# A change to a kernel

A Trainium2 kernel in raw Bass. Each change is traced through the code before it is run; then its result is given, and at the end why.

## The inputs

From the reference program:

~~~python
kernel_name = 'mk_pixart_seq_d4_seqx_r4_d05e4d'
~~~

The reference program's inputs, by name, type and shape:

~~~text
x: float32 [2, 1024, 256]
ctx_1024: float32 [2, 64, 256]
cond_1024: float32 [2, 256]
L0_xcond_Wq: float32 [256, 256]
L0_xcond_bq: float32 [256]
L0_xcond_Wkv: float32 [256, 512]
L0_xcond_bkv: float32 [512]
L0_xcond_Wp: float32 [256, 256]
L0_xcond_bp: float32 [256]
L0_xcond_Wss_q: float32 [256, 512]
L0_xcond_bss_q: float32 [512]
L0_xcond_Wss_kv: float32 [256, 512]
L0_xcond_bss_kv: float32 [512]
L1_xcond_ln_gamma: float32 [256]
L1_xcond_ln_beta: float32 [256]
L1_xcond_Wq: float32 [256, 256]
L1_xcond_Wk: float32 [256, 256]
L1_xcond_Wv: float32 [256, 256]
L1_xcond_router_W: float32 [768, 3]
L1_xcond_router_b: float32 [3]
L1_xcond_e_w1: float32 [3, 768, 512]
L1_xcond_e_b1: float32 [3, 512]
L1_xcond_e_w2: float32 [3, 512, 256]
L1_xcond_e_b2: float32 [3, 256]
L1_xcond_gate_w1: float32 [768, 256]
L1_xcond_gate_b1: float32 [256]
L1_xcond_gate_w2: float32 [256, 256]
L1_xcond_gate_b2: float32 [256]
L1_xcond_out_w: float32 [256, 256]
L1_xcond_out_b: float32 [256]
L2_xcond_W_mod: float32 [256, 1536]
L2_xcond_b_mod: float32 [1536]
L2_xcond_W_qkv: float32 [256, 768]
L2_xcond_b_qkv: float32 [768]
L2_xcond_W_proj: float32 [256, 256]
L2_xcond_b_proj: float32 [256]
L2_xcond_W_qc: float32 [256, 256]
L2_xcond_b_qc: float32 [256]
L2_xcond_W_kvc: float32 [256, 512]
L2_xcond_b_kvc: float32 [512]
L2_xcond_W_cproj: float32 [256, 256]
L2_xcond_b_cproj: float32 [256]
L2_xcond_W_mlp1: float32 [256, 1024]
L2_xcond_b_mlp1: float32 [1024]
L2_xcond_W_mlp2: float32 [1024, 256]
L2_xcond_b_mlp2: float32 [256]
L3_xcond_w_ada: float32 [256, 2304]
L3_xcond_b_ada: float32 [2304]
L3_xcond_w_qkv: float32 [256, 768]
L3_xcond_b_qkv: float32 [768]
L3_xcond_w_so: float32 [256, 256]
L3_xcond_b_so: float32 [256]
L3_xcond_w_q: float32 [256, 256]
L3_xcond_b_q: float32 [256]
L3_xcond_w_kv: float32 [256, 512]
L3_xcond_b_kv: float32 [512]
L3_xcond_w_co: float32 [256, 256]
L3_xcond_b_co: float32 [256]
L3_xcond_w_m1: float32 [256, 2048]
L3_xcond_b_m1: float32 [2048]
L3_xcond_w_m2: float32 [1024, 256]
L3_xcond_b_m2: float32 [256]
~~~

## The kernel

This version passes the check below. Parts that the changes do not touch are left out, as marked.

~~~python
from contextlib import ExitStack
import numpy as np
import concourse.bass as bass
import concourse.mybir as mybir
F32 = mybir.dt.float32
F32R = mybir.dt.float32r
ALU = mybir.AluOpType
ACT = mybir.ActivationFunctionType
X = mybir.AxisListType.X
P = 128
D = 256
KC = D // P
# ... lines 13 to 15 left out
NB = 2
# ... lines 17 to 21 left out
S = 64
SHIFT = 64
E = 3
RH = 512
MC = E * RH // P
# ... lines 27 to 73 left out
def build(nc, out, g):
    es = ExitStack()
    with es:
# ... lines 77 to 147 left out
        (wq0, wp0, w1, w2, wv2, wg1, wg2, wout, wqk2), e0 = weights(RA, [
            ("wq0", [P, KC, D]), ("wp0", [P, KC, D]), ("w1", [P, E, KC, RH]),
            ("w2", [P, MC, D]), ("wv2", [P, KC, D]), ("wg1", [P, KC, D]), ("wg2", [P, KC, D]), ("wout", [P, KC, D]),
# ... lines 151 to 203 left out
        w2p = [at("w2hi", [P, MC, D], F32R, RC1 + 12 * K1), at("w2lo", [P, MC, D], F32R, RA + 16 * K1)]
# ... lines 205 to 234 left out
        ps = es.enter_context(nc.psum_tensor("ps", [P, 8, 512], F32))
# ... lines 236 to 256 left out
        weight_hi, e_split, hs1_hi, hs1_lo, re_done = (sem(n) for n in ("weight_hi", "e_split", "hs1_hi", "hs1_lo", "re_done"))
# ... lines 258 to 317 left out
        def _(sp):
# ... lines 319 to 355 left out
            for b in range(B):
                sp.wait_ge(w2_done, b * 2 * MC + 2 * MC)
# ... lines 358 to 382 left out
        def _(pe):
# ... lines 384 to 492 left out
            for b in range(B):
                v_ctx, kw = v_ctx2[:, b, :, :, :], kw2[:, b, :, :]
                def keep_busy(bank, times):
                    for _ in range(times):
                        pe.matmul(ps[:, bank, :], filler[:, 0:P], filler[:, :], start=True, stop=True)
# ... lines 498 to 525 left out
                    for c in range(KC):
                        if sources[c + 1] is not None:
                            pe.wait_ge(*sources[c + 1])
                        for t in range(TB):
                            ins = pe.matmul(ps[:, bank + t // 2, t % 2 * D:(t % 2 + 1) * D], src[:, k, c, t * P:(t + 1) * P], w[:, c, :],
                                            start=False, stop=c == KC - 1 and t % 2 == 1)
                            if c == KC - 1 and t % 2:
                                ins.then_inc(y_turned, 1)
                def context_attention(i, norm, col, wq, step, w):
                    t0, h0, u0 = b * T + T // 2 * i, b * 2 * NB + NB * i, b * 2 * N_CU + N_CU * i
                    def token_scores(j):
                        if j % 2:
                            pe.wait_ge(cm_read, t0 + j)
                        for t in range(2 * j, 2 * j + 2):
                            for c in range(KC):
                                for r in range(4):
                                    rows, o = slice(32 * r, 32 * r + 32), t % 2 * D + c * P
                                    ins = pe.matmul(ps[:, 4 * (j // 2) + r, o:o + P], qT[rows, t // TB, c, t % TB * P:(t % TB + 1) * P],
                                                    kpair[rows, c, :, :].rearrange("p h s -> p (h s)"), start=True, stop=True)
                        ins.then_inc(cm_ready, 1)
                    def turn_maxima(k):
                        pe.wait_ge(cm_read, t0 + 2 * (k + 1))
                        for t in range(TB):
                            ins = pe.transpose(ps[:, 6 * k, t * P:(t + 1) * P], mxw[:, TB * k + t, :], ident[:, :])
                        ins.then_inc(cm_turned, 1)
                    def key_scores(u):
                        k, c = u // KC, u % KC
                        if u:
                            pe.wait_ge(cs_exp, 2 * (u0 + u))
                        else:
                            pe.wait_ge(maxT_ready, h0 + 1)
                        for r in range(4):
                            rows = slice(32 * r, 32 * r + 32)
                            pe.matmul(ps[:, r, :], kpair[rows, c, :, :].rearrange("p h s -> p (h s)"), qT[rows, k, c, :], start=True, stop=False)
                        if u == KC:
                            pe.wait_ge(maxT_ready, h0 + NB)
                        for r in range(4):
                            rows = slice(32 * r, 32 * r + 32)
                            ins = pe.matmul(ps[:, r, :], minus_max[rows, c, :], maxT[rows, k, :], start=False, stop=True)
                        ins.then_inc(cs_ready, 1)
                    def sums(u):
                        bank = (4, 6, 4, 0)[u]
                        pe.wait_ge(cs_exp, 2 * (u0 + u) + 2)
                        if u == 0:
                            pe.wait_ge(cm_read, t0 + T // 2)
                        if u == 2:
                            pe.wait_ge(co_ready, u0 + 1)
                        for r in range(4):
                            ins = pe.matmul(ps[32 * r:32 * r + 32, bank + 1, :], ones_pair[:, :], ctxT[:, u % 2, r, :], start=True, stop=True)
                        ins.then_inc(csum_done, 1)
                    def values(u):
                        bank = (4, 6, 4, 0)[u]
                        for r in range(4):
                            ins = pe.matmul(ps[32 * r:32 * r + 32, bank, :], v_ctx[:, i, 4 * (u % KC) + r, :], ctxT[:, u % 2, r, :], start=True, stop=True)
                        ins.then_inc(cpv_done, 1)
                    led = i == 0 and b > 0
                    if not led:
                        if i == 0:
                            pe.wait_ge(set_dve, 14)
                        if i == 1:
                            keep_busy(4, 5)
                        ln(norm, 0)
                        if i == 1:
                            keep_busy(4, 2)
                        if i == 0:
                            pe.wait_ge(wq_ld, 2 * 16)
                        query(i, 0, col, wq)
                        if i == 0:
                            pe.wait_ge(set_act, 7)
                        ln(norm, 1)
                    pe.wait_ge(qT_ready, b * 2 * N_Q + 2 * i + 1)
                    pe.wait_ge(kpair_ready, b * 2 + i + 1)
                    if led:
                        linear(6, wq, 0, hT[:, 1], (hT_ready, b * 2 * N_HT + 2 * (col + 1))).then_inc(q_done, 1)
                        pe.wait_ge(x_final, b * NB)
                        token_scores(0)
                    else:
                        token_scores(0)
                        linear(6, wq, 0, hT[:, 1], (hT_ready, b * 2 * N_HT + 2 * (col + 1))).then_inc(q_done, 1)
                        token_scores(1)
# ... lines 606 to 611 stand in the diff
                    key_scores(0)
                    token_scores(3)
                    key_scores(1)
                    sums(0)
                    turn_maxima(1)
                    values(0)
                    key_scores(2)
                    sums(1)
                    values(1)
                    key_scores(3)
                    sums(2)
                    values(2)
                    sums(3)
                    values(3)
                    row = (R_BP0, R_BCP)[i]
                    projection(row, 0, w, oT, 2, (None, (co_ready, u0 + 2), None))
                    projection(row, 1, w, oT, 4 + 2 * i, ((co_ready, u0 + 3 - i), (co_ready, u0 + 3), (co_ready, u0 + 4)))
                    keep_busy(6 * (1 - i), 5)
                    ln(step + 1, 0, bank=2 * i)
                context_attention(0, 0, 0, wq0, 0, wp0)
                pe.wait_ge(ra_ld, b * N_RA + N_RA)
                n0, j0 = b * 2 * MC, b * 2 * E
                def evidence_scores(k):
                    pe.wait_ge(hT_ready, b * 2 * N_HT + 2 * (2 + k + 1))
                    if k == 1:
                        pe.wait_ge(hs1_hi, b * NB + NB)
                    for t in range(TB):
                        for c in range(KC):
                            ins = pe.matmul(ps[:, 3 + k, t * (S + E):(t + 1) * (S + E)], hT[:, k, c, t * P:(t + 1) * P], kw[:, c, :],
                                            start=c == 0, stop=c == KC - 1)
                    ins.then_inc(p1s_done, 1)
                def gate_tokens(k):
                    for m in range(KC):
                        for c in range(KC):
                            ins = pe.matmul(ps[:, 6 - 4 * k + m, :], wg1[:, c, m * P:(m + 1) * P], hT[:, k, c, :], start=c == 0, stop=False)
                    ins.then_inc(g0_done, 1)
                def turn_evidence(k):
                    pe.wait_ge(p1_ready, b * NB + k + 1)
                    pe.sem_inc(passed, 1)
                    for t in range(TB):
                        ins = pe.transpose(ps[:, 2 + 3 * k, t * P:(t + 1) * P], p1[:, k, t, :, :].rearrange("p a s -> p (a s)"), ident[:, :])
                    ins.then_inc(p1_turned, 1)
                def through_evidence(bank, m, k):
                    pe.matmul(ps[:, bank, :], vw[:, m * P:(m + 1) * P], p1T[:, k, :], start=False, stop=False)
                    return pe.matmul(ps[:, bank, :], vw[0:S, m * P:(m + 1) * P], p1lo[:, k, :], start=False, stop=True)
                def logits(k, tiles=range(TB)):
                    pe.wait_ge(p1T_ready, b * NB + k + 1)
                    if k == 0:
                        pe.wait_ge(vw_ready, b + 1)
                    for t in tiles:
                        rows, cols = slice(t * P, (t + 1) * P), slice(MC * P + D, MC * P + D + E)
                        pe.matmul(ps[:, 2 + 3 * k, t * E:(t + 1) * E], p1T[:, k, rows].bitcast(F32), vw[:, cols].bitcast(F32), start=True, stop=False)
                        ins = pe.matmul(ps[:, 2 + 3 * k, t * E:(t + 1) * E], p1lo[:, k, rows].bitcast(F32), vw[0:S, cols].bitcast(F32), start=False, stop=True)
                        if t == TB - 1:
                            ins.then_inc(lg_done, 1)
                def gate_evidence(k):
                    for m in range(KC):
                        ins = through_evidence(6 - 4 * k + m, MC + m, k)
                    ins.then_inc(g1_done, 1)
                def turn_logits(k):
                    pe.wait_ge(lg_ready, b * NB + k + 1)
                    if k == 1:
                        pe.wait_ge(pbc_ready, j0 + 2)
                    pe.sem_inc(passed, 1)
                    for t in range(TB):
                        ins = pe.transpose(ps[0:E, 3, t * P:(t + 1) * P], lg[:, k, t, :], ident[:, :])
                    ins.then_inc(lg_turned, 1)
                def spread_probability(k, e):
                    pe.wait_ge(pT_made, b * NB + k + 1)
                    if e == 2:
                        pe.wait_ge(pbc_ready, j0 + E * k + 1)
                    elif k == 1:
                        pe.wait_ge(g1_ready, b * NB + 2)
                    pe.matmul(ps[:, 2 + e % 2, :], sel_r[:, e, :], pT[:, 0, :], start=True, stop=False)
                    pe.matmul(ps[:, 2 + e % 2, :], sel_r[:, e, :], pT[:, 1, :], start=False, stop=True).then_inc(pbc_done, 1)
                def gate_out(k):
                    pe.wait_ge(g1_ready, b * NB + k + 1)
                    if k == 0:
                        pe.wait_ge(pbc_ready, j0 + 2 * E)
                    else:
                        pe.wait_ge(gT_ready, b * NB + 1)
                    for m in range(KC):
                        ins = linear(2 + m, wg2, m, g1[k])
                    ins.then_inc(g2_done, 1)
                def routed_out(k):
                    pe.wait_ge(re_done, j0 + E * k + E)
                    if k == 0:
# ... lines 699 to 705 stand in the diff
                    if n >= 2:
                        pe.wait_ge(h1_act, n0 + n - 1)
                    cols = slice(m % 4 * P, (m % 4 + 1) * P)
# ... lines 709 to 714 stand in the diff
                        pe.matmul(ps[:, n % 2, :], w1p[0][:, m // 4, c, cols], hTlo[:, k, c, :], start=False, stop=False)
                def hidden_evidence(n):
                    through_evidence(n % 2, n % MC, n // MC).then_inc(h1_done, 1)
                def expert_out(n):
                    j, m = n // 4, n % MC
                    if n == 0:
                        pe.wait_ge(g1_ready, b * NB + 1)
                    elif n == 4:
                        pe.wait_ge(lg_ready, b * NB + NB)
                    elif n % 4 == 0:
                        pe.wait_ge(re_done, j0 + j - 1)
                    pe.wait_ge(h1_ready, n0 + n + 1)
                    for c in range(KC):
                        for i, (w_, part) in enumerate(((w2p[0], rhi[n % 4][:, :]), (w2p[1], rhi[n % 4][:, :]), (w2p[0], rlo[:, n % 4, :]))):
                            ins = pe.matmul(ps[:, 6 - 2 * (j % 2) + c, :], w_[:, m, c * P:(c + 1) * P], part,
                                            start=n % 4 == 0 and i == 0, stop=n % 4 == 3 and i == 2)
                    ins.then_inc(w2_done, 1)
# ... lines 732 to 763 stand in the diff
                    elif n == 7:
                        turn_logits(1)
                    elif n == 8:
                        pe.wait_ge(pT_made, b * NB + NB)
                        pe.wait_ge(pbc_ready, j0 + E)
                        gate_tokens(1)
                        gate_evidence(1)
                    elif n == 9:
                        spread_probability(1, 0)
                        spread_probability(1, 1)
                    elif n == 10:
                        spread_probability(1, 2)
                    elif n == 11:
                        gate_out(0)
                    elif n == 13:
                        gate_out(1)
                    elif n == 15:
                        routed_out(0)
                    elif n == 17:
                        residual(1, 0, bank=2, whole=True)
                    elif n == 20:
                        ln(2, 0, bank=2)
                def values(k):
                    pe.wait_ge(hT_ready, b * 2 * N_HT + 2 * (4 + k + 1))
                    for t in range(TB):
                        for c in range(KC):
                            ins = pe.matmul(ps[:, 4 * k + 2 + t // 2, t % 2 * D:(t % 2 + 1) * D], hT[:, k, c, t * P:(t + 1) * P],
                                            wv2[:, c, :], start=c == 0, stop=c == KC - 1)
                    ins.then_inc(v_done, 1)
                values(0)
                routed_out(1)
                linear(0, wqk2, 0, hT[:, 0]).then_inc(full_done, 1)
                residual(1, 1)
                pe.wait_ge(v_ready, b * NB + 1)
                linear(2, wqk2, KC, hT[:, 0]).then_inc(full_done, 1)
                keep_busy(6, 9)
                ln(2, 1)
                keep_busy(6, 4)
                uses, keys = [0], [0]
                entry_of = {}
                def take():
                    n = uses[0]
                    uses[0] += 1
                    if n >= 2:
                        pe.wait_ge(ring_read, b * N_RING + n - 1)
                    return 2 * (n % 2)
                def take_key():
                    n = keys[0]
                    keys[0] += 1
                    if n >= 3:
                        pe.wait_ge(st_read, b * N_KEY + n - 2)
                    return 4 + n % 3
                def full_step(j):
                    qk, k, c = j // 2 % 2, j // 4, j % 2
                    ins = pe.matmul(ps[:, 4 + 2 * qk + k, :], wqk2[:, c, (qk * KC + 1) * P:(qk * KC + 2) * P], hT[:, k, c, :], start=c == 0, stop=c == KC - 1)
                    if j in (5, 7):
                        ins.then_inc(full_done, 1)
                def query_scores(p, u):
                    e, t = 1 - u % 2, u // 2
                    r = slice(64 * e, 64 * e + 3 * HD)
                    bank = take()
                    for half in range(2):
                        ins = pe.matmul(ps[:, bank + half, :], qx[r, p % 4, t * P:(t + 1) * P], kx[r, p % 4, half * 512:(half + 1) * 512],
                                        start=True, stop=True)
                    ins.then_inc(ring_ready, 1)
                def turn_maxima(p):
                    bank = take_key()
                    pe.wait_ge(mt_ready, b * NP + p + 1)
                    pe.transpose(ps[0:4 * T, bank, 0:P], mhl[:, p % 2, :, :, :].rearrange("p e i t -> p (e i t)").bitcast(F32), ident[:, :]).then_inc(st_ready, 1)
                def key_scores(p, u, half):
                    kc, e = u // 2, u % 2
                    r = slice(64 * e, 64 * e + KA)
                    bank = take_key()
                    entry_of[2 * T * p + u] = keys[0]
                    pe.matmul(ps[:, bank, :], kx[r, p % 4, kc * P:(kc + 1) * P], qx[r, p % 4, half * 512:(half + 1) * 512],
                              start=True, stop=True).then_inc(st_ready, 1)
                def weigh_values(w, part):
                    p, kc = w // T, w % T
                    pe.wait_ge(st_read, b * N_KEY + entry_of[2 * w + 1])
                    if kc == 0 and part == 0 and p >= 1:
# ... lines 844 to 866 left out
                keep_busy(7, 7)
                for n in range(-LEAD, UNITS):
# ... lines 869 to 880 left out
                    if m >= 4 and n < 4:
                        keep_busy(4 if m < 2 * T else 7, 3 if n < 0 else 1)
# ... lines 883 to 939 left out
                keep_busy(0, 3)
# ... lines 941 to 971 left out
                def window_tokens(u, part):
# ... lines 973 to 985 left out
                    for r in (part, 2 + part):
                        rows = slice(32 * r, 32 * r + 32)
# ... lines 988 to 994 left out
                def window_scores(u):
# ... lines 996 to 1003 left out
                    for odd in range(2):
                        for r in range(4):
                            rows = slice(32 * r, 32 * r + 32)
                            pe.matmul(ps[:, 4 + r, odd * P:(odd + 1) * P], kp3[rows, k, odd, c, o:o + P], qT[rows, k, c, o:o + P], start=True, stop=False)
                        for r in range(4):
                            rows = slice(32 * r, 32 * r + 32)
# ... lines 1010 to 1125 left out
                def down(n):
# ... lines 1127 to 1132 left out
                    for j in range(KC):
                        cols = slice(j * P, (j + 1) * P)
                        for i, (w, part) in enumerate(((hi[:, cols], prod_hi), (w3b_lo[:, m, cols], prod_hi), (hi[:, cols], prod_lo))):
# ... lines 1136 to 1139 left out
                keep_busy(6, 10)
                projection(R_B_SA, 1, wso, oT, 4, (None, (wo_ready, u0 + N_UNIT), None))
                top_scores(2)
                keep_busy(6, 8)
                for t in range(TB):
                    if t:
                        top_scores(t + 2)
                        keep_busy(5, 4)
                        top_turn_outputs(t - 1)
                        keep_busy(5, 10)
                    top_turn(t)
                    top_values(t)
                    if t == 0:
                        keep_busy(6, 5)
                        ln(6, 1)
                        keep_busy(6, 4)
                        query(2, 1, 14, wq3)
                keep_busy(5, 4)
# ... lines 1158 to 1164 left out
                keep_busy(5, 8)
                ln(7, 0, 6)
                keep_busy(5, 8)
# ... lines 1168 to 1218 left out
        def _(act):
# ... lines 1220 to 1252 left out
            for e in range(E + 1):
                act.wait_ge(set_pe, 10 + e)
                for bb in range(B):
                    r = slice(S * bb, S * bb + S)
                    if e == 0:
                        act.activation(vw2[r, bb, MC * P + D:MC * P + D + E], ps[r, 7, D:D + E], ACT.Copy)
                        ins = act.activation(vw2[r, bb, MC * P:MC * P + D], ps[r, 7, 0:D], ACT.Copy)
# ... lines 1260 to 1263 left out
            for b in range(B):
                mod = mod2[:, b, :]
                def ln(i, k, cols, bank=None, b=b):
                    bank = 4 * k if bank is None else bank
                    act.wait_ge(ln_turned, b * 2 * N_LN + 2 * i + k + 1)
                    def evict(dst, c):
                        if cols is None:
                            return act.activation(dst, ps[:, bank + c, :], ACT.Copy)
                        table, scale, bias = cols
# ... lines 1273 to 1280 left out
                    if i == 1:
                        for c in range(KC):
                            ins = evict(high(c), c)
                        ins.then_inc(hs1_hi, 1)
# ... lines 1285 to 1294 left out
                def context_attention(i, norm, norm_cols, col, next_ln, cols):
# ... lines 1296 to 1318 left out
                    ln(next_ln, 0, cols, 2 * i)
# ... lines 1320 to 1329 left out
                def gate_hidden(k):
                    act.wait_ge(g1_done, b * NB + k + 1)
                    for m in range(KC):
                        ins = act.activation(g1[k][:, m, :], ps[:, 6 - 4 * k + m, :], ACT.Silu, bias=mod[:, M_HB + MC + m:M_HB + MC + m + 1])
# ... lines 1334 to 1339 left out
                n0 = b * NB * MC
# ... lines 1341 to 1343 left out
                for n in range(NB * MC):
                    m = n % MC
# ... lines 1346 to 1581 left out
        def _(dve):
# ... lines 1583 to 1615 left out
            def context_values(i, bank):
                for b in range(B):
                    for odd in range(2):
                        r = slice(S * odd, S * odd + S)
# ... lines 1620 to 1695 left out
            plus_biases(M_HB + MC, 2, E, 1, KC)
# ... lines 1697 to 1714 left out
            for b in range(B):
# ... lines 1716 to 1786 left out
                def tokens1_lo(k):
                    dve.wait_ge(hs1_hi, b * NB + k + 1)
# ... lines 1789 to 1807 left out
                n0, j0 = b * NB * MC, b * 2 * E
# ... lines 1809 to 1848 left out
                for n in range(NB * MC):
# ... lines 1850 to 1903 left out
                def low_part(qk, k):
                    dve.wait_ge(hi_ready, b * 6 + 2 * k + qk + 1)
                    col, r = (C_BQ2, C_BK2)[qk], slice(k * BLK, (k + 1) * BLK)
# ... lines 1907 to 2110 left out
        def _(pool):
# ... lines 2112 to 2120 left out
            for b in range(B):
# ... lines 2122 to 2137 left out
                for i, (parts, w, dims) in enumerate(((w1p, w1, "p e c n -> p (e c n)"), (w2p, w2, "p m n -> p (m n)"))):
                    hi, lo, whole = (t[(slice(None),) * len(t.shape)].rearrange(dims) for t in (parts[0], parts[1], w))
# ... lines 2140 to 2171 left out
                pool.wait_ge(h1_done, b * NB * MC + NB * MC)
                pool.wait_ge(w2_done, b * NB * MC + NB * MC)
# ... lines 2174 to 2301 left out
~~~

## The check

Each version is built for the chip and then run in the instruction-level simulator with its race detector on. The run must end, and the outputs must be finite and agree with the reference within bounds. A version can fail by a data race, a semaphore race, a deadlock, NaN or inf, wrong values, a read of memory that it has not written, or a refusal by the build. The simulator fills memory that was never written with NaN and refuses most reads of bytes that still belong to an earlier tile. The race detector takes semaphore waits and drains, with what follows from them, as order. Queue order serves between TensorE's matmuls and transposes, except in the row-tile case below; on another engine it does not order a compute instruction's write after an earlier compute instruction's read, whatever the distance. It also counts as data races, when nothing orders them, two engines on one PSUM bank and 32-partition quadrant, reads included; two matmuls from different row tiles of one tiling mode into one bank and quadrant; and two Pool instructions in which different Q7 cores both read or both write the same 16 partitions, the cores being counted from each operand's start partition. A wait on an engine's compute instruction covers its earlier compute instructions. Most reads of SBUF or PSUM bytes last written under another tensor's name are refused, padding included.

## Change 1, to the kernel above

~~~diff
--- before.py
+++ after.py
@@ -606,6 +606,7 @@
                     linear(7, wq, 1, hT[:, 1]).then_inc(q_done, 1)
                     if led:
                         token_scores(1)
+                        keep_busy(5, 9)
                     turn_maxima(0)
                     pe.wait_ge(qT_ready, b * 2 * N_Q + 2 * i + 2)
                     token_scores(2)
@@ -699,7 +700,7 @@
                         pe.wait_ge(gT_ready, b * NB + NB)
                     for m in range(KC):
                         linear(2 + 4 * k + m, wout, m, rT[k]).then_inc(y_done, 1)
-                def hidden_tokens(n):
+                def hidden_high(n):
                     k, m = n // MC, n % MC
                     if m == 0:
                         pe.wait_ge(hs1_hi, b * NB + k + 1)
@@ -709,6 +710,9 @@
                     for w_ in range(2):
                         for c in range(KC):
                             pe.matmul(ps[:, n % 2, :], w1p[w_][:, m // 4, c, cols], hs1[:, k, c, :], start=(w_, c) == (0, 0), stop=False)
+                def hidden_low(n):
+                    k, m = n // MC, n % MC
+                    cols = slice(m % 4 * P, (m % 4 + 1) * P)
                     if m == 0:
                         pe.wait_ge(hs1_lo, b * NB + k + 1)
                     for c in range(KC):
@@ -732,32 +736,40 @@
                 keep_busy(3, 4)
                 evidence_scores(0)
                 gate_tokens(0)
+                pe.wait_ge(hs1_hi, b * NB + 1)
+                keep_busy(1, 4)
                 turn_evidence(0)
                 pe.wait_ge(e_split, b * 2 + 2)
-                hidden_tokens(0)
+                hidden_high(0)
+                hidden_high(1)
+                hidden_low(0)
                 pe.wait_ge(p1T_ready, b * NB + 1)
                 pe.wait_ge(vw_ready, b + 1)
                 gate_evidence(0)
                 hidden_evidence(0)
-                hidden_tokens(1)
+                hidden_low(1)
                 hidden_evidence(1)
                 ln(1, 1)
                 for n in range(2, 2 * MC + 2):
                     if n < 2 * MC:
-                        hidden_tokens(n)
+                        hidden_high(n)
+                        hidden_low(n)
                         if n == 2:
                             logits(0, (0, 1))
+                        elif n == 3:
+                            logits(0, (2, 3))
+                        elif n == 5:
+                            logits(1, (0, 1))
                         hidden_evidence(n)
                     expert_out(n - 2)
                     if n == 2:
-                        logits(0, (2, 3))
                         evidence_scores(1)
                     elif n == 4:
                         turn_evidence(1)
                         turn_logits(0)
                     elif n == 5:
                         spread_probability(0, 0)
-                        logits(1)
+                        logits(1, (2, 3))
                     elif n == 6:
                         spread_probability(0, 1)
                         spread_probability(0, 2)
~~~

### Trace

1. Hunks, in order.
 - Hunk a: `keep_busy(5, 9)` is added to the `led` path (i == 0, b > 0), after `token_scores(1)` and before `turn_maxima(0)`. It touches PSUM bank 5.
 - Hunk b: `hidden_tokens(n)` becomes `hidden_high(n)`, which keeps the waits on `hs1_hi` and `h1_act`.
 - Hunk c: the rest becomes `hidden_low(n)`, with the wait on `hs1_lo`. Bank is n % 2 in both, and `k, m, cols` are formed again.
 - Hunk d: a wait `hs1_hi >= b*NB+1` and `keep_busy(1, 4)` go before `turn_evidence(0)`. The start-up order becomes high(0), high(1), low(0), gate evidence, evidence(0), low(1), evidence(1).
 - Hunk e: `logits(0, (2, 3))` moves from after `expert_out(0)` at n = 2 to n = 3, before `hidden_evidence(3)`. `logits(1)` is split: tiles 0 and 1 before `hidden_evidence(5)`, tiles 2 and 3 after `spread_probability(0, 0)`.

2. Hunk a: does another engine still use bank 5? On the led path, PE has passed `qT_ready` for the first query, `kpair_ready`, the `hT_ready` wait inside `linear(6, ...)`, and `x_final >= b*NB`. A default `ln(…, 1)` puts its transposes in banks 4 and 5, and their eviction gives `hT_ready`, which is already awaited. `token_scores(0)` and `(1)` use banks 0 to 3 (4*(j//2)+r with j//2 = 0), and the q products use banks 6 and 7. The next real user is `token_scores(2)`, r = 1, with `start=True`, so the filler values are discarded. The tail of the previous batch (lines 1168 to 1218) is left out; no printed line shows a bank 5 reader beyond those waits.

3. Is there a row-tile clash in bank 5? `keep_busy` is a 128-row matmul. `token_scores(2)` writes bank 5 from a 32-row tile, which is another tiling mode. The check names only different row tiles of one mode. Queue order serves.

4. Hunks b and c: are the operands complete? For n = 0, high issues four matmuls (two w_ times KC = 2) into bank 0, the first with `start=True`, none with stop. `hidden_low(0)` adds two with `start=False`, and `through_evidence(0, ...)` closes with `stop=True`. `hidden_low` uses k, m, c and cols, all defined in it. The terms of each sum keep their order: high, low, evidence.

5. Hunk c with two groups open: high(0) opens bank 0 and high(1) opens bank 1. The Trainium skill's PSUM page says a first matmul clears the written bits of its own 2 KiB bank only, so high(1) leaves bank 0's partial sum alone. `gate_evidence(0)` goes to banks 6 and 7. No start falls into bank 1 between high(1) and evidence(1).

6. Hunk d, `keep_busy(1, 4)`: who reads bank 1? The last `ln(step + 1, 0, bank=2 * i)` with i = 0 transposes into banks 0 and 1. ACT evicts through `ps[:, bank + c, :]`, c = 0 and 1, and `ins.then_inc(hs1_hi, 1)` sits on the second high copy. PE has also passed `hT_ready` in `evidence_scores(0)`, so both kinds of eviction lie behind its waits. Earlier contents (sums of u = 3) are behind `co_ready`, u0+4, awaited in the second projection.

7. Might DVE's `tokens1_lo(0)` read banks 0 and 1 after `hs1_hi`? Its body is left out. A hint comes from k = 1: `evidence_scores(1)` overwrites bank 4, which holds `ln(1, 1)`, after waiting only for `hT_ready` and `hs1_hi`, before the k = 1 wait on `hs1_lo` at n = 12. That fits a low part taken from SBUF. The old `hidden_tokens(0)` also wrote bank 0 before its own `hs1_lo` wait. On these lines bank 1 is free.

8. Hunk d: can the earlier `hs1_hi` wait stall for ever? The increment is in ACT's `ln(next_ln, 0, cols, 2 * i)` inside `context_attention`. The transposes it needs were issued in the PE's own `context_attention`. Nothing printed makes it depend on `p1_turned` or `passed`.

9. Are high(1)'s weights and activations ready? `w1p` stands behind `e_split >= b*2+2`, and `hs1[:, 0]` behind `hs1_hi`. For low(1), the `hs1_lo` wait in low(0) covers `hTlo[:, 0]`. At n = 12, high waits `hs1_hi` b*NB+2 and low waits `hs1_lo` b*NB+2. n = 2 still waits `h1_act` n0+1, and n = 23 waits n0+22.

10. Hunk e, k = 0: bank 2. Between tiles 0, 1 and tiles 2, 3 now lie evidence(2) in bank 0, `expert_out(0)` in banks 6 and 7, `evidence_scores(1)` in bank 4 and the matmuls of hidden 3 in bank 1. None touches bank 2. Each tile's start and stop matmuls are adjacent, so a later start that clears the bits loses nothing. `lg_done` still rises once, at t = 3, and `turn_logits(0)` at n = 4 follows it.

11. Does that delay close a cycle? Before `lg_done` for k = 0, PE now also needs `hT_ready` and `hs1_hi` for `ln(1, 1)`, and `h1_act` n0+2. The units 0 and 1 and the transposes of `ln(1, 1)` were issued before. A cycle needs ACT to wait for k = 0's logits before evicting unit 1 or `ln(1, 1)`. ACT's loop from line 1346 is left out; no printed line shows such an order.

12. Hunk e, k = 1: bank 5. `turn_evidence(1)` at n = 4 writes it; `p1T_ready >= b*NB+2` precedes tiles 0 and 1. Until tiles 2 and 3, only evidence(5) in bank 1, `expert_out(3)` in banks 6 and 7 and the spread in bank 2 intervene. `expert_out(4)` at n = 6 writes banks 4 and 5 after `lg_ready` b*NB+NB. Nothing overwrites bank 5 early.

13. Can PE hang at n = 5? It waits for `p1T_ready` before giving `h1_done` n0+6. A hang needs the evicting engine to take unit 5 or the pbc copy before p1T of k = 1. The transposes leave PE at n = 4, before hidden 5, so an eviction after unit 4 fits. The deciding ACT and DVE loop lines are left out, so the question stays open as a risk.

14. Weighing: banks, accumulation groups, semaphore counts and operand readiness close on printed lines. No semaphore gains or loses an increment. The riskiest new access is `keep_busy(1, 4)`, closed by the `hs1_hi` wait directly above it. The main remaining danger is a deadlock from the earlier `p1T_ready` wait at n = 5, which no printed line supports. The forecast is a pass, with deadlock as the next likeliest result.

Verdict before the run: it passes the check (chance of passing: 69 in 100).

### Result

The version passed the check.

## Why change 1 passed

A near version failed with a data race:

~~~text
PsumBankConflict: PSUM bank conflict (core 0): PE WRITE(ps) and the earlier Activation READ(ps) both use PSUM bank 1, partitions 0-31, and nothing orders them: the earlier instruction is Activation instruction #67 and engine PE is only synchronized with Activation instructions through #65.
Prior Instruction I-9788 : ACT Activation out=[dt.float32r@hs1_174_set+512:[[2048, 128], [1, 512]]] in=[dt.float32@ps_set+512:[[4096, 128], [1, 512]], dt.float32@colT_64_set+71:[[128, 128], [1, 1]], dt.float32@colT_64_set+69:[[128, 128], [1, 1]], 0] func=ActivationFunctionType.Identity  update:S[hs1_hi]++1
[cut]
~~~

From that version to this one:

~~~diff
--- before.py
+++ after.py
@@ -737,4 +737,5 @@
                 evidence_scores(0)
                 gate_tokens(0)
+                pe.wait_ge(hs1_hi, b * NB + 1)
                 keep_busy(1, 4)
                 turn_evidence(0)
~~~

The easiest place to break is `keep_busy(1, 4)`, a filler that writes PSUM bank 1 while ACT may still be evicting the layer norm from it. ACT's branch for `i == 1` loops `ins = evict(high(c), c)` over banks 0 and 1, and `ins.then_inc(hs1_hi, 1)` sits on the last copy. The line that keeps it right is `pe.wait_ge(hs1_hi, b * NB + 1)`, directly above the filler.

The near version lacks that line alone. Its message names the ACT read at `ps_set+512`, which is bank 1, writing `hs1_174_set+512` with `update:S[hs1_hi]++1`. That is Activation #67, and PE was synchronized only through #65. So the `hT_ready` wait in `evidence_scores(0)` did not cover it. The message does not print the PE instruction; likely it is a `keep_busy(1, 4)` matmul.

In the kernel before the change, `hidden_tokens(0)` waited for `hs1_hi` before `hidden_tokens(1)` first wrote bank 1. The new filler came before that wait.

The deciding rule, in the check and the message, is that two engines on one bank and quadrant need an order. The Trainium skill's PSUM page gives the same rule as a chip collision error; the near version on a chip is not run.

The trace in hindsight. The forecast was right. Step 6 decided it, by finding the increment on the second high copy; the near run confirms that `hT_ready` alone is too little.

One false step: step 7's "after waiting only for `hT_ready` and `hs1_hi`". Between `ln(1, 1)` and that bank 4 write PE also waits for `h1_act` n0+1, `p1T_ready`, `vw_ready`, `g1_ready` b*NB+1 and `h1_ready` n0+1. The hint about `tokens1_lo` is therefore weaker.

Steps 2, 7, 11 and 13 met left-out lines: the previous batch's tail, `tokens1_lo` and the ACT and DVE loops. Step 14's claim that the banks "close on printed lines" is therefore too strong, since steps 2 and 7 rest on left-out ones. The pass settles them for the check: no reported conflict in banks 5 or 1, and no hang from the moved `logits`. It settles nothing about the chip.

To carry over. When filler matmuls are placed ahead of existing work in a PSUM bank, find the last instruction of each other engine that uses that bank and check that waits and drains, with what follows from them, order PE after that instruction, not only after an earlier one.
